# A change to a kernel

A Trainium2 kernel in raw Bass. Each change is traced through the code before it is run; then its result is given, and at the end why.

## The inputs

The reference program's inputs, by name, type and shape:

~~~text
x: float32 [8, 256, 256]
ctx_1024: float32 [8, 256, 256]
g_xattn: float32 [1]
g_ffn: float32 [1]
L0_xattn_Wq: float32 [256, 256]
L0_xattn_Wk: float32 [256, 256]
L0_xattn_Wv: float32 [256, 256]
L0_ffn_Wg: float32 [8, 256]
L0_ffn_W1: float32 [8, 512, 256]
L0_ffn_b1: float32 [8, 512]
L0_ffn_A1: float32 [8, 16, 256]
L0_ffn_B1: float32 [8, 512, 16]
L0_ffn_W2: float32 [8, 256, 512]
L0_ffn_b2: float32 [8, 256]
L0_ffn_A2: float32 [8, 16, 512]
L0_ffn_B2: float32 [8, 256, 16]
L0_ffn_W3: float32 [8, 512, 256]
L0_ffn_b3: float32 [8, 512]
L0_ffn_A3: float32 [8, 16, 256]
L0_ffn_B3: float32 [8, 512, 16]
~~~

## The kernel

This version passes the check below. Parts that the changes do not touch are left out, as marked.

~~~python
from contextlib import ExitStack
import numpy as np
import concourse.bass as bass
from concourse import mybir
F32 = mybir.dt.float32
F32R = mybir.dt.float32r
BF16 = mybir.dt.bfloat16
I32 = mybir.dt.int32
U32 = mybir.dt.uint32
ALU = mybir.AluOpType
ACT = mybir.ActivationFunctionType
AX = mybir.AxisListType.X
P = 128
B, S, D = 8, 256, 256
E, HID, R, K = 8, 512, 16, 2
TOK = B * S
NJ = TOK // P
CH = D // P
HC = HID // P
TPB = S // P
NT_SLOTS = TOK * K // P + E - 1
XBUF = 4
XRING = 3
KJ = K * NJ
JA = NJ - 2 * TPB
JB = NJ - JA
SPARE = JB + 1
NV = JA * K + E * SPARE
NA = NV - E * SPARE - E
KA, KB, KQ = K * JA, K * JB, 8
BRING = 4
BSLOT = (0, 1, 2, 0, 1, 3, 2, 0, 1, 3, 2, 0, 1, 3, 2, 0)
TURN = E // 2
FIXED = 6
SAFE = -(-(JA * P - (E - 1) * (P - 1)) // P)
EPS = 1e-5
GAMMA = 0.96875
KINDS = 3
WCOL = CH * HID
UNITS = 2 * KINDS
UC = WCOL // 2
LCOL = D + HID
LROWS = 3 * R
KEPT = 5
NSTAGE = 8
LAST_TWO = E * UNITS - 2
BCOL = 2 * HID + D
C_TRI, C_IOTA, C_SEG = 0, P, 2 * P
C_HI = 3 * P
C_TILE = C_HI + KJ
C_E = C_TILE + NT_SLOTS
C_P = C_E + E
C_PAD = C_P + 1
C_END = C_PAD + 1
def flamingo(nc, x, ctxT, wqkv, tables, mask, gates_in, w_all, lora, biases, wgT, ident_in, consts, out):
    xn2_d = nc.dram_tensor("xn2_rows", (TOK, D + K), F32, kind="Internal").ap()
    out_rows = out.rearrange("b s d -> (b s) d")
    lora_d = nc.dram_tensor("lora_parts", (E - KEPT, LROWS, KINDS * LCOL), F32, kind="Internal").ap()
    lora_rows = lora_d.rearrange("e (r a) c -> (e r) a c", a=3)
    whole = ExitStack()
    with whole:
        def sb(stack, name, shape, dt=F32):
            return stack.enter_context(nc.sbuf_tensor(name, shape, dt))
        def sem(name):
            return whole.enter_context(nc.semaphore(name))
        bank = [whole.enter_context(nc.psum_tensor(f"bank{i}", [P, 512], F32)) for i in range(8)]
        WH = sb(whole, "WH", [P, E * KINDS * WCOL], F32R)
        WL = sb(whole, "WL", [P, E * KINDS * WCOL], BF16)
# ... lines 69 to 109 left out
        LS = [sb(folds, f"LS{i}", [P, LCOL], F32R) for i in range(2)]
# ... lines 111 to 117 left out
        OHB = sb(late, "OHB", [P, K, E, JB], BF16); HB = sb(late, "HB", [P, E, NJ], BF16); HSB = sb(late, "HSB", [P, E, NJ], BF16)
        ZB = sb(late, "ZB", [P, E, JB]); PKB = sb(late, "PKB", [P, K, E, JB]); posB = sb(late, "posB", [P, K, JB])
        posiB = sb(late, "posiB", [P, KB], I32); sliB = sb(late, "sliB", [P, KB], I32); vliB = sb(late, "vliB", [P, KB], I32)
        slB = sb(late, "slB", [P, KB]); vlB = sb(late, "vlB", [P, KB])
        BSB = sb(late, "BSB", [P, KB, P], BF16)
        INB = sb(late, "INB", [P, KB, NV], BF16); ATB = sb(late, "ATB", [P, KB, NV], BF16); PPB = sb(late, "PPB", [P, KB, NV], BF16)
# ... lines 124 to 130 left out
        ETB = sb(late, "ETB", [1, NT_SLOTS - NA, E]); PVB = sb(late, "PVB", [1, NT_SLOTS - NA, E])
# ... lines 132 to 147 left out
        INA = sb(slots, "INA", [P, KA, NV], BF16); ATA = sb(slots, "ATA", [P, KA, NV], BF16); PPA = sb(slots, "PPA", [P, KA, NV], BF16)
        BSA = sb(slots, "BSA", [P, KA // KQ, P, KQ], BF16)
        slots.close()
        xh = [sb(tiles, f"xh{p}", [P, D], F32R) for p in range(2)]
        xl = [sb(tiles, f"xl{p}", [P, D], F32R) for p in range(2)]
        xb = [sb(tiles, f"xb{p}", [P, D], BF16) for p in range(2)]
        h1 = sb(tiles, "h1", [P, HID])
        g = sb(tiles, "g", [P, HID])
        gh = sb(tiles, "gh", [P, HID], F32R); gl = sb(tiles, "gl", [P, HID], F32R)
        gb = sb(tiles, "gb", [P, HID], BF16)
        ys = [sb(tiles, f"ys{p}", [P, D]) for p in range(2)]
        first = ExitStack()
        gidxA = sb(first, "gidxA", [P, NV], I32); sidxA = sb(first, "sidxA", [P, NV], U32)
        is1A = sb(first, "is1A", [P, NV]); is0A = sb(first, "is0A", [P, NV])
        valA = sb(first, "valA", [P, NV])
        BB = [sb(first, f"BB{r}", [P, BCOL]) for r in range(BRING)]
        first.close()
        BA = sb(tiles, "BA", [P, E, BCOL])
        tiles.close()
        gidxB, sidxB = cst[:, C_TRI:C_TRI + NV].bitcast(I32), cst[:, C_TRI + NV:C_TRI + 2 * NV].bitcast(U32)
        is1B, is0B = cst[:, C_SEG:C_SEG + NV], cst[:, C_SEG + NV:C_SEG + 2 * NV]
        s_waited = sem("s_waited")
        s_kw, s_ktab, s_vtab, s_tab, s_gin, s_cst = sem("s_kw"), sem("s_ktab"), sem("s_vtab"), sem("s_tab"), sem("s_gin"), sem("s_cst")
        s_xload, s_ctx = [sem(f"s_xload{r}") for r in range(XRING)], [sem(f"s_ctx{p}") for p in range(2)]
        s_stage = [sem(f"s_stage{i}") for i in range(NSTAGE)]
        s_lraw, s_lhi, s_lround = sem("s_lraw"), sem("s_lhi"), sem("s_lround")
        s_lstore = sem("s_lstore")
        s_lrest = [sem(f"s_lrest{i}") for i in (1, 2)]
        s_ls = [sem(f"s_ls{i}") for i in range(KINDS)]
        s_store, s_last = sem("s_store"), sem("s_last")
        s_eps, s_tg = sem("s_eps"), sem("s_tg")
        s_idle, s_lzero = sem("s_idle"), sem("s_lzero")
        s_unit, s_add, s_wh, s_wl = sem("s_unit"), sem("s_add"), sem("s_wh"), sem("s_wl")
        s_kproj, s_vproj, s_qproj = sem("s_kproj"), sem("s_vproj"), sem("s_qproj")
        s_krot, s_qrot, s_kT, s_qT, s_v = sem("s_krot"), sem("s_qrot"), sem("s_kT"), sem("s_qT"), sem("s_v")
        s_scores, s_ret, s_out, s_x2 = sem("s_scores"), sem("s_ret"), sem("s_out"), sem("s_x2")
        s_mv1, s_sd1, s_nm1, s_xn, s_xnTp, s_xnT = sem("s_mv1"), sem("s_sd1"), sem("s_nm1"), sem("s_xn"), sem("s_xnTp"), sem("s_xnT")
        s_mv2, s_sd2, s_nm2, s_xn2, s_xn2Tp, s_xn2T = (sem("s_mv2"), sem("s_sd2"), sem("s_nm2"), sem("s_xn2"), sem("s_xn2Tp"),
                                                 sem("s_xn2T"))
        s_logit, s_L = sem("s_logit"), sem("s_L")
        s_ln = sem("s_ln")
        s_top, s_two = sem("s_top"), sem("s_two")
        s_r = sem("s_r")
        s_bb, s_ba = [sem(f"s_bb{r}") for r in range(BRING)], [sem(f"s_ba{x}") for x in range(E)]
        s_h1b, s_h3b, s_b2g = sem("s_h1b"), sem("s_h3b"), sem("s_b2g")
        s_fixed, s_grid = sem("s_fixed"), sem("s_grid")
        s_oh, s_H, s_rank, s_slots = sem("s_oh"), sem("s_H"), sem("s_rank"), sem("s_slots")
        s_ind, s_bs, s_hi, s_pp = sem("s_ind"), sem("s_bs"), sem("s_hi"), sem("s_pp")
        s_rows, s_routed, s_eid, s_col = sem("s_rows"), sem("s_routed"), sem("s_eid"), sem("s_col")
        s_e2, s_dl, s_w = sem("s_e2"), sem("s_dl"), sem("s_w")
        s_gates, s_gates_d, s_g0, s_gs = sem("s_gates"), sem("s_gates_d"), sem("s_g0"), sem("s_gs")
        s_xg = [sem(f"s_xg{q}") for q in range(XBUF)]
        s_xT, s_xh, s_xl, s_xb = sem("s_xT"), sem("s_xh"), sem("s_xl"), sem("s_xb")
        s_h1, s_h3, s_silu, s_g = sem("s_h1"), sem("s_h3"), sem("s_silu"), sem("s_g")
        s_gT, s_gh, s_gl, s_gb = sem("s_gT"), sem("s_gh"), sem("s_gl"), sem("s_gb")
        s_y, s_ys = sem("s_y"), sem("s_ys")
        s_scat = [sem(f"s_scat{p}") for p in range(2)]
        block = whole.enter_context(nc.Block())
        pK, pQ, pV, pT, pS, pO = bank[:6]
        pW = bank[6:8]
        pL = pQ[:, 0:TPB * E]
        def batch_steps(step):
            for s in range(B):
                step(s, s % 2, s >= 1, s >= 2)
        def tile_steps(engine, step):
            for i in range(NT_SLOTS):
                step(i, i % XBUF, i == 0, i + 1 < NT_SLOTS)
        def half(s, u):
            return (s - u) // 2
        def pos_wait(eng, sm, val):
            if not isinstance(val, int) or val > 0:
                eng.wait_ge(sm, val)
        def stage_of(n):
            return n % NSTAGE if n < LAST_TWO else n - LAST_TWO
        def stage_loads(n):
            return n // NSTAGE + (1 if n < LAST_TWO else 2)
        def stage_last(n):
            return n - NSTAGE if n < LAST_TWO else n - UNITS
        def ls_of(s, kind):
            if s == E - 1 and kind == KINDS - 1:
                return 0, s * KINDS + 1
            return kind, (s - 1) * KINDS + kind + 1
        def bias_loads(i):
            return 16 * BSLOT[:i + 1].count(BSLOT[i])
        def settle(eng):
            eng.sem_inc(s_waited, 1)
        idle_x = tA[:].rearrange("p m t -> p (m t)").bitcast(BF16)
        lspace = lambda e: WH[:, e * KINDS * WCOL:e * KINDS * WCOL + KINDS * LCOL]
        lraw = lspace(KEPT - 1).bitcast(F32)
        lpart = [lspace(KEPT + i) for i in range(3)]
        lA = [(k * LCOL, k * LCOL + (D if k < 2 else HID)) for k in range(KINDS)]
        lB = [(lA[k][1], (k + 1) * LCOL) for k in range(KINDS)]
        spare_w = WH[:, (E - 1) * KINDS * WCOL:E * KINDS * WCOL]
        class carve:
            at = 0
        def spare(n, dt):
            words = -(-n * (2 if dt == BF16 else 4) // 32) * 8
            part = spare_w[:, carve.at:carve.at + words].bitcast(dt)
            carve.at += words
            return part[:, 0:n]
        trimA, onesA = spare(P, BF16), spare(P, BF16)
        OHA = spare(K * E * JA, BF16).rearrange("p (k e j) -> p k e j", k=K, e=E)
        HA, HSA = spare(E * NJ, BF16), spare(E * NJ, BF16)
        HA3 = HA.rearrange("p (e j) -> p e j", e=E)
        ZA = spare(E * JA, F32).rearrange("p (e j) -> p e j", e=E)
        PKA = spare(K * E * JA, F32).rearrange("p (k e j) -> p k e j", k=K, e=E)
        posA = spare(KA, F32).rearrange("p (k j) -> p k j", k=K)
        posiA, sliA, vliA = spare(KA, I32), spare(KA, I32), spare(KA, I32)
        slA, vlA = spare(KA, BF16), spare(KA, BF16)
        tiA, tsA, F9 = spare(E, I32), spare(E, I32), spare(E + 1, F32)
        c5 = spare(E, F32)
        cFA = spare(E, F32)
        ETA = spare(NA * E, F32).rearrange("p (i e) -> p i e", e=E)
        efA = spare(NA, F32)
        dlA, e2A, denA, waA, wbA = (spare(JA, F32) for _ in range(5))
        viA, gofA, nhA = spare(NV, I32), spare(NV, F32), spare(NV, F32)
        kj1 = spare(KJ, BF16)
        junk, junk2 = spare(1, F32), spare(1, F32)
        kjA = spare(KA * NV, BF16).rearrange("p (w v) -> p w v", v=NV)
        slots_x = last_low.rearrange("p (s w) -> p s w", w=KQ)
        w_dst = lambda t, e, m: t[:, bass.ds((e * UNITS + m) * UC, UC)]
        @block.sync
        def _(sp):
            def load_x(t):
                sp.dma_start(xs[t][:], x[t]).then_inc(s_xload[t], 16)
            def load_ctx(t, u):
                sp.dma_start(cx[u][:], ctxT[t]).then_inc(s_ctx[u], 16)
            def load_factors(s, u, kind):
                lb, before = ls_of(s, kind)
                pos_wait(sp, s_unit, 2 * before)
                cols = slice(kind * LCOL, (kind + 1) * LCOL)
                if s == 0:
                    sp.wait_ge(s_lzero, kind + 1)
                if s >= KEPT:
                    if s == KEPT and kind == 0:
                        sp.wait_ge(s_lstore, 3 * 16)
                    sp.dma_start(LS[lb][0:LROWS, :].bitcast(F32), lora_d[s - KEPT, :, cols]).then_inc(s_ls[lb], 3 * 16)
                    return
                for part in range(3):
                    if s == 0 and kind == 0:
                        if part == 0:
                            sp.wait_ge(s_lhi, 1)
                        else:
                            sp.wait_ge(s_lround, part)
                            sp.wait_ge(s_lrest[part - 1], KINDS)
                    sp.dma_start(LS[lb][part * R:(part + 1) * R, :].bitcast(F32), lpart[part][s * R:(s + 1) * R, cols].bitcast(F32)
                                 ).then_inc(s_ls[lb], 16)
            def load_weights(s, u, kind):
                for m in (2 * kind, 2 * kind + 1):
                    n = s * UNITS + m
                    pos_wait(sp, s_wl, stage_last(n) + 1)
                    b = stage_of(n)
                    sp.dma_start(stage[b][:, :], w_all[s, m]).then_inc(s_stage[b], 16)
            def load_units(s, u, kind):
                load_factors(s, u, kind)
                if s > 0:
                    load_weights(s, u, kind)
            load_x(0)
            sp.dma_start(cx[0][:], ctxT[0]).then_inc(s_ctx[0], 16)
            sp.dma_start(wq[:, 1], wqkv[:, 1]).then_inc(s_kw, 16)
            sp.dma_start(tab_k, tables[:, 2:4]).then_inc(s_ktab, 16)
            sp.dma_start(ident[:], ident_in).then_inc(s_vtab, 16)
            sp.dma_start(wq[:, 2], wqkv[:, 2]).then_inc(s_vtab, 16)
            sp.dma_start(lraw, lora).then_inc(s_lraw, 16)
            sp.dma_start(wq[:, 0], wqkv[:, 0]).then_inc(s_tab, 16)
            sp.dma_start(tab_q[:], tables[:, 0:2]).then_inc(s_tab, 16)
            sp.dma_start(msk, mask).then_inc(s_tab, 16)
            sp.dma_start(wg[:], wgT).then_inc(s_tab, 16)
            load_x(1)
            load_ctx(1, 1)
            sp.dma_start(cst[:], consts).then_inc(s_cst, 16)
            for kind in range(KINDS):
                load_weights(0, 0, kind)
            for s in range(E - 1):
                for kind in range(KINDS):
                    load_units(s, s % 2, kind)
            def load_biases(i):
                r = BSLOT[i]
                if i == 0:
                    sp.wait_ge(s_eid, 1)
                e = sp.value_load(eid[0:1, i:i + 1], min_val=0, max_val=E - 1)
                if i == 0:
                    sp.wait_ge(s_scores, B)
                elif i == 1:
                    sp.wait_ge(s_out, B)
                    sp.wait_ge(s_xg[0], 16)
                elif i == 2:
                    sp.wait_ge(s_xg[2], 16)
                    sp.wait_ge(s_x2, B)
                    sp.wait_ge(s_last, 16)
                    sp.wait_ge(s_xn2, B)
                elif i < 5:
                    sp.wait_ge(s_h3b, i - 2)
                    sp.wait_ge(s_b2g, i - 2)
                elif i == 5:
                    sp.wait_ge(s_logit, B)
                    sp.wait_ge(s_store, 32 * B - 16)
                else:
                    sp.wait_ge(s_h3b, i - BRING + 1)
                    sp.wait_ge(s_b2g, i - BRING + 1)
                if i == 4:
                    sp.wait_ge(s_scat[0], 16)
                if i > BRING:
                    sp.wait_ge(s_scat[(i - BRING - 1) % 2], 16 * ((i - BRING - 1) // 2 + 1))
                sp.dma_start(BB[r][:], biases[bass.ds(e, 1), :].to_broadcast([P, BCOL])).then_inc(s_bb[r], 16)
            load_units(E - 1, 1, 0)
            load_factors(E - 1, 1, 1)
            load_biases(0)
            sp.wait_ge(s_x2, B)
            sp.dma_start(out_rows[(B - 1) * S:B * S, 0:D].rearrange("(t p) d -> p t d", p=P), x2[:]).then_inc(s_last, 16)
            load_biases(1)
            load_weights(E - 1, 1, 1)
            load_units(E - 1, 1, 2)
            for i in range(2, NA):
                load_biases(i)
            for ex in range(E):
                i = NA + ex
                if ex == 0:
                    sp.wait_ge(s_eid, 2)
                    sp.wait_ge(s_routed, 2)
                    sp.wait_ge(s_gates_d, 32)
                    sp.wait_ge(s_h3b, NA - 2)
                    sp.wait_ge(s_b2g, NA - 2)
                if ex == E - TURN:
                    sp.wait_ge(s_h3b, NA)
                    sp.wait_ge(s_b2g, NA)
                sp.wait_ge(s_scat[(i - BRING - 1) % 2], 16 * ((i - BRING - 1) // 2 + 1))
                sp.dma_start(BA[:, (ex + TURN) % E, :], biases[ex:ex + 1, :].to_broadcast([P, BCOL])).then_inc(s_ba[ex], 16)
            sp.wait_ge(s_scat[0], 16 * ((NT_SLOTS + 1) // 2))
            sp.wait_ge(s_scat[1], 16 * (NT_SLOTS // 2))
        @block.tensor
        def _(pe):
            def keep_clock(n, src, dst=pW[0]):
                for _ in range(n):
                    nc.tensor.matmul(dst[:, :], src[:, 0:P], src[:, 0:512], start=True, stop=True)
            pe.wait_ge(s_idle, 1)
            keep_clock(12, idle_x)
            pe.wait_ge(s_kw, 16)
            def unit(s, u, m):
                kind, n = m // 2, s * UNITS + m
                lb, before = ls_of(s, kind)
                if m % 2 == 0:
                    pe.wait_ge(s_ls[lb], 3 * 16 * (s + 1 if lb == kind else E + 1))
                pos_wait(pe, s_add, n - 1)
                L = LS[lb]
                if kind < 2:
                    c = m % 2
                    last = nc.tensor.matmul(pW[m % 2][:, :], L[:, c * P:(c + 1) * P], L[:, D:LCOL], start=True, stop=True)
                else:
                    for h in range(2):
                        c = 2 * (m % 2) + h
                        last = nc.tensor.matmul(pW[m % 2][:, h * D:(h + 1) * D], L[:, c * P:(c + 1) * P], L[:, HID:LCOL],
                                                start=True, stop=True)
                last.then_inc(s_unit, 1)
            def transposes(src, sig, dst=pT):
                for t in range(TPB):
                    for c in range(CH):
                        last = nc.tensor.transpose(dst[:, c * S + t * P:c * S + (t + 1) * P], src[:, t, c * P:(c + 1) * P],
                                                   ident[:])
                last.then_inc(sig, 1)
            def scores(s):
                pe.wait_ge(s_kT, 2 * s)
                pe.wait_ge(s_qT, 2 * s)
                for kb in range(TPB):
                    o, n = kb * S, S - kb * P
                    for m in range(2):
                        last = nc.tensor.matmul(pS[:, o:o + n], kT[:, m, kb * P:(kb + 1) * P], qT[:, m, kb * P:S],
                                                start=(m == 0), stop=(m == 1))
                last.then_inc(s_scores, 1)
            def logits(b, dst):
                pe.wait_ge(s_xn2T, b + 1)
                pos_wait(pe, s_L, b)
                for t in range(TPB):
                    for c in range(CH):
                        last = nc.tensor.matmul(dst[:, t * E:(t + 1) * E], xn2T[:, c, t * P:(t + 1) * P], wg[:, c, :],
                                                start=(c == 0), stop=(c == CH - 1))
                last.then_inc(s_logit, 1)
            def attend(s, vv):
                pe.wait_ge(s_ret, s)
                pe.wait_ge(s_v, s)
                pos_wait(pe, s_x2, s - 1)
                nc.tensor.matmul(pO[:, 0:D], ret[:, 0:P], vv[:, 0, :], start=True, stop=True)
                nc.tensor.matmul(pO[:, D:2 * D], ret[:, P:2 * P], vv[:, 0, :], start=True, stop=False)
                nc.tensor.matmul(pO[:, D:2 * D], ret[:, 2 * P:3 * P], vv[:, 1, :], start=False, stop=True
                                 ).then_inc(s_out, 1)
            def step(s, u, two, three):
                def units(*ms):
                    if two:
                        for m in ms:
                            unit(s - 1, 1 - u, m)
                pe.wait_ge(s_ctx[u], 16 * (half(s, u) + 1))
                pos_wait(pe, s_krot, s)
                for m in range(2):
                    for c in range(CH):
                        last = nc.tensor.matmul(pK[:, m * S:(m + 1) * S], wq[:, 1, c, m * P:(m + 1) * P], cx[u][:, c, :],
                                                start=(c == 0), stop=(c == CH - 1))
                last.then_inc(s_kproj, 1)
                if three:
                    pe.wait_ge(s_xn2, s - 1)
                    transposes(xn2, s_xn2Tp)
                if two:
                    scores(s)
                units(0, 1)
                if three:
                    pe.wait_ge(s_qrot, s)
                    logits(s - 2, pL)
                if two:
                    attend(s, v[1 - u])
                else:
                    pe.wait_ge(s_vtab, 2 * 16)
                if three:
                    pe.wait_ge(s_xn2T, s - 1)
                pe.wait_ge(s_xn, s + 1)
                transposes(xn, s_xnTp)
                units(2, 3)
                if not two:
                    pe.wait_ge(s_tab, 4 * 16)
                pe.wait_ge(s_xnT, s + 1)
                pos_wait(pe, s_qrot, s)
                pos_wait(pe, s_L, s - 1)
                for m in range(2):
                    for c in range(CH):
                        last = nc.tensor.matmul(pQ[:, m * S:(m + 1) * S], wq[:, 0, c, m * P:(m + 1) * P], xnT[:, c, :],
                                                start=(c == 0), stop=(c == CH - 1))
                last.then_inc(s_qproj, 1)
                pos_wait(pe, s_v, s)
                for t in range(TPB):
                    for c in range(CH):
                        last = nc.tensor.matmul(pV[:, t * D:(t + 1) * D], cx[u][:, c, t * P:(t + 1) * P], wq[:, 2, c, :],
                                                start=(c == 0), stop=(c == CH - 1))
                last.then_inc(s_vproj, 1)
                if s == B - 1:
                    ranks(1, pK, trimA, onesA, HA, HSA)
                units(4, 5)
            def ranks(n, dst, tri, ones, H, HS):
                pe.wait_ge(s_krot, B)
                pe.wait_ge(s_H, n)
                nc.tensor.matmul(dst[:, 0:P], tri, H, start=True, stop=False)
                nc.tensor.matmul(dst[:, 0:P], ones, HS, start=False, stop=True).then_inc(s_rank, 1)
            batch_steps(step)
            pe.wait_ge(s_xn2, B - 1)
            transposes(xn2, s_xn2Tp)
            scores(B)
            pe.wait_ge(s_qrot, B)
            logits(B - 2, pL)
            for c in range(KA // KQ):
                pe.wait_ge(s_hi, c + 1)
                pe.wait_ge(s_pp, c + 1)
                pe.wait_ge(s_bs, c + 1)
                for w in range(KQ):
                    kj = c * KQ + w
                    nc.tensor.matmul(pK[:, P:P + NV], BSA[:, c, :, w], ATA[:, kj, :], start=(kj == 0), stop=False)
                    last = nc.tensor.matmul(pK[:, P:P + NV], BSA[:, c, :, w], PPA[:, kj, :], start=False, stop=(kj == KA - 1))
                last.then_inc(s_slots, 1)
            attend(B, v[1])
            unit(E - 1, 1, 0)
            unit(E - 1, 1, 1)
            keep_clock(5, WL, pS)
            pX, pH1, pH3, pG, pY = bank[0], bank[1], bank[2], bank[3], bank[4]
            def x_transposes(i, q):
                pe.wait_ge(s_xg[q], 16 * ((i - q) // XBUF + 1))
                if i > 0:
                    pe.wait_ge(s_xh, i)
                    pe.wait_ge(s_xb, i)
                    pe.wait_ge(s_xl, i)
                for c in range(CH):
                    last = nc.tensor.transpose(pX[:, c * P:(c + 1) * P], xg[q][:, c * P:(c + 1) * P], ident[:])
                last.then_inc(s_xT, 1)
            def up(dst, i, p, e, kind, sig):
                pos_wait(pe, s_h1b if kind == 0 else s_h3b, i)
                for part, (lhs, W, ready) in enumerate(((xh, WH, s_xh), (xl, WH, s_xl), (xb, WL, s_xb))):
                    if kind == 0:
                        pe.wait_ge(ready, i + 1)
                    for c in range(CH):
                        last = nc.tensor.matmul(dst[:, :], lhs[p][:, c * P:(c + 1) * P],
                                                W[:, bass.ds(e * (UNITS * UC) + (2 * kind + c) * UC, HID)],
                                                start=(part == 0 and c == 0), stop=(part == 2 and c == CH - 1))
                last.then_inc(sig, 1)
            def g_transposes(i):
                pe.wait_ge(s_g, i + 1)
                for c in range(HC):
                    last = nc.tensor.transpose(pG[:, c * P:(c + 1) * P], g[:, c * P:(c + 1) * P], ident[:])
                last.then_inc(s_gT, 1)
            def down(i, e):
                pos_wait(pe, s_ys, i)
                for part, (lhs, W, ready) in enumerate(((gh, WH, s_gh), (gl, WH, s_gl), (gb, WL, s_gb))):
                    pe.wait_ge(ready, i + 1)
                    for c in range(HC):
                        last = nc.tensor.matmul(pY[:, 0:D], lhs[:, c * P:(c + 1) * P],
                                                W[:, bass.ds(e * (UNITS * UC) + 4 * UC + c * D, D)],
                                                start=(part == 0 and c == 0), stop=(part == 2 and c == HC - 1))
                last.then_inc(s_y, 1)
            regs = [pe.alloc_register(f"expert{q}") for q in range(XBUF)]
            def expert(q):
                return pe.snap(regs[q], min_val=0, max_val=E - 1)
            def read_expert(i, q):
                if i in (0, NA):
                    pe.wait_ge(s_eid, 1 if i < NA else 2)
                pe.reg_load(regs[q], eid[0:1, i:i + 1])
            def tile(i, q, first, more):
                p = q % 2
                up(pH1, i, p, expert(q), 0, s_h1)
                if not first:
                    g_transposes(i - 1)
                if more:
                    x_transposes(i + 1, (q + 1) % XBUF)
                if first:
                    pe.wait_ge(s_wl, (E - 2) * UNITS + 4)
                up(pH3, i, p, expert(q), 1, s_h3)
                if more:
                    read_expert(i + 1, (q + 1) % XBUF)
                if not first:
                    if i == 1:
                        pe.wait_ge(s_wl, (E - 1) * UNITS)
                    down(i - 1, expert((q - 1) % XBUF))
                if i == 0:
                    unit(E - 1, 1, 2)
                    unit(E - 1, 1, 3)
                if i == 1:
                    unit(E - 1, 1, 4)
                    unit(E - 1, 1, 5)
                    pe.wait_ge(s_xn2, B)
                    transposes(xn2, s_xn2Tp, pO)
                if i == 2:
                    logits(B - 1, pO)
                if i == 4:
                    pe.wait_ge(s_top, 2 * B)
# ... lines 575 to 594 left out
        def _(act):
# ... lines 596 to 599 left out
            def store_factors(part):
                act.wait_ge(s_lhi, 1)
                if part > 0:
                    act.wait_ge(s_lround, part)
                    act.wait_ge(s_lrest[part - 1], KINDS)
                act.dma_start(lora_rows[:, part, :], lpart[part][KEPT * R:E * R, :].bitcast(F32)).then_inc(s_lstore, 16)
            def round_factors():
                act.wait_ge(s_lraw, 16)
                nc.scalar.activation(lpart[0], lraw, ACT.Copy).then_inc(s_lhi, 1)
            def pair_factors():
                for part, cols in ((1, lB), (2, lA)):
                    for a, b in cols:
                        last = nc.scalar.activation(lpart[part][:, a:b], lraw[:, a:b], ACT.Copy)
                    last.then_inc(s_lround, 1)
            def weight_hi(s, u, m):
                act.wait_ge(s_add, s * UNITS + m + 1)
                nc.scalar.activation(w_dst(WH, s, m), stage[stage_of(s * UNITS + m)][:, :], ACT.Copy).then_inc(s_wh, 1)
            def normal(src, rs, nm, dst, sig):
                for t in range(TPB):
                    last = nc.scalar.activation(dst[:, t, :], src[:, t, :], ACT.Identity, scale=rs[:, t:t + 1],
                                                bias=nm[:, t:t + 1])
                last.then_inc(sig, 1)
            def first_two(b):
                act.wait_ge(s_top, 2 * b + 2)
                nc.scalar.activation(M2[:, b * TPB:(b + 1) * TPB, :], M8[:, :, 0:K], ACT.Copy).then_inc(s_two, 1)
                nc.scalar.activation(idxf[:, :, b * TPB:(b + 1) * TPB], I8[:, :, 0:K].rearrange("p t k -> p k t"), ACT.Copy
                                     ).then_inc(s_two, 1)
            def copy_xn2T(src):
                nc.scalar.activation(xn2T[:].rearrange("p c t -> p (c t)"), src[:, :], ACT.Copy).then_inc(s_xn2T, 1)
            def next_batch(t, u):
                r = t % XRING
                pos_wait(act, s_x2, t - XRING + 1)
                act.dma_start(xs[r][:] if r < 2 else xs[r], x[t]).then_inc(s_xload[r], 16)
                act.dma_start(cx[u][:], ctxT[t]).then_inc(s_ctx[u], 16)
            def store_rows(b):
                rows = bass.ds(b * S, S)
                act.wait_ge(s_x2, b + 1)
                act.wait_ge(s_xn2, b + 1)
                if b < B - 1:
                    act.dma_start(out_rows[rows, 0:D].rearrange("(t p) d -> p t d", p=P), x2[:]).then_inc(s_store, 16)
                act.dma_start(xn2_d[rows, 0:D].rearrange("(t p) d -> p t d", p=P), xn2[:]).then_inc(s_store, 16)
            def deviation(b):
                act.wait_ge(s_mv2, b + 1)
                nc.scalar.activation(sd2[:], mv2[:, :, 1], ACT.Sqrt, bias=eps_t[:]).then_inc(s_sd2, 1)
            def gates(n, wa, wb, j0, j1):
                act.wait_ge(s_w, n + 1)
                for k, w in enumerate((wa, wb)):
                    nc.scalar.activation(gate[:, j0:j1, k], w, ACT.Copy, scale=tg[:, 1:2]).then_inc(s_gates, 1)
                act.wait_ge(s_gates, K * n)
                act.dma_start(xn2_d[j0 * P:j1 * P, D:D + K].rearrange("(j p) k -> p j k", p=P), gate[:, j0:j1, :]
                              ).then_inc(s_gates_d, 16)
# ... lines 651 to 720 left out
            def x_parts(i, p):
                act.wait_ge(s_xT, i + 1)
                pos_wait(act, s_h3, i - 1)
                nc.scalar.activation(xh[p][:], pX[:, 0:D], ACT.Copy).then_inc(s_xh, 1)
                nc.scalar.activation(xb[p][:], pX[:, 0:D], ACT.Copy).then_inc(s_xb, 1)
            def g_high(i):
                act.wait_ge(s_gT, i + 1)
                pos_wait(act, s_y, i)
                nc.scalar.activation(gh[:], pG[:, :], ACT.Copy).then_inc(s_gh, 1)
            def g_short(i):
                act.wait_ge(s_gh, i + 1)
                nc.scalar.activation(gb[:], gh[:].bitcast(F32), ACT.Copy).then_inc(s_gb, 1)
            def first_gate(i, q, v):
                act.wait_ge(s_xg[q], 16 * ((i - q) // XBUF + 1))
                pos_wait(act, s_gs, i)
                is0 = is0A if i < NA else is0B
                nc.scalar.activation(g0, is0[:, bass.ds(v, 1)], ACT.Copy, scale=xg[q][:, D:D + 1]).then_inc(s_g0, 1)
            def both_gates(i, q, v):
                is1 = is1A if i < NA else is1B
                act.wait_ge(s_g0, i + 1)
                pos_wait(act, s_ys, i - XBUF + 1)
                nc.scalar.activation(gs[q], is1[:, bass.ds(v, 1)], ACT.Identity, scale=xg[q][:, D + 1:D + 2], bias=g0
                                     ).then_inc(s_gs, 1)
            places = [None, None]
            def read_places(i):
                if i == 0:
                    act.wait_ge(s_routed, 1)
                if i == NA:
                    act.wait_ge(s_routed, 2)
                    act.wait_ge(s_eid, 2)
                places[0] = act.value_load(vid[0:1, i:i + 1], min_val=0, max_val=NV - 1)
                if i > NA:
                    places[1] = act.value_load(bid[0:1, i - 1:i], min_val=0, max_val=E - 1)
            def scaled_bias(i, q, at):
# ... lines 755 to 763 left out
                if i >= 2:
                    act.wait_ge(s_scat[p], 16 * half(i, p))
                nc.scalar.activation(ys[p][:], b2, ACT.Copy, scale=gs[q]).then_inc(s_b2g, 1)
            def tile(i, q, first, more):
# ... lines 768 to 821 left out
        def _(pool):
            def weight_lo(s, u, m):
                pool.wait_ge(s_wh, s * UNITS + m + 1)
                nc.gpsimd.tensor_tensor(w_dst(WL, s, m), stage[stage_of(s * UNITS + m)][:, :], w_dst(WH, s, m).bitcast(F32),
                                        ALU.subtract).then_inc(s_wl, 1)
            def rotated(dst, sig):
                nc.gpsimd.tensor_tensor(dst[:, 0, :], tA[:, 0, :], tB[:, 1, :], ALU.subtract).then_inc(sig, 1)
                nc.gpsimd.tensor_tensor(dst[:, 1, :], tA[:, 1, :], tB[:, 0, :], ALU.add).then_inc(sig, 1)
# ... lines 830 to 854 left out
            def place(i):
                return pool.value_load(vid[0:1, i:i + 1], min_val=0, max_val=NV - 1)
            def one_column(dst, src, i, v):
                nc.gpsimd.tensor_copy(dst[:, i:i + 1], src[:, bass.ds(v, 1)]).then_inc(s_col, 1)
                column[0] += 1
                pool.wait_ge(s_col, column[0])
# ... lines 861 to 880 left out
            def scatter(i):
# ... lines 882 to 888 left out
                else:
                    pool.wait_ge(s_scat[1 - p], 16 * ((i + p) // 2))
                pool.wait_ge(s_ys, i + 1)
                nc.gpsimd.indirect_dma_start(out=out_rows, out_offset=bass.IndirectOffsetOnAxis(ap=cols[:, i:i + 1], axis=0),
                                             in_=ys[p][:], in_offset=None, bounds_check=TOK - 1,
                                             oob_is_err=False, compute_op=ALU.add).then_inc(s_scat[p], 16)
            pool.wait_ge(s_eid, 1)
            v1 = place(1)
# ... lines 897 to 913 left out
        def _(dve):
            def add(s, u, m):
                n = s * UNITS + m
                b = stage_of(n)
                dve.wait_ge(s_unit, n + 1)
                dve.wait_ge(s_stage[b], 16 * stage_loads(n))
                nc.vector.tensor_tensor(stage[b][:, :], pW[m % 2][:, :], stage[b][:, :], ALU.add).then_inc(s_add, 1)
            def rotate(bankt, which, row, sig=None):
                dst = (tA, tB)[row]
                t = (tab_k if which == 2 else tab_q)[:, row, :].unsqueeze(1).to_broadcast([P, 2, S])
                last = nc.vector.tensor_tensor(dst[:], bankt[:, :].rearrange("p (m t) -> p m t", m=2), t, ALU.mult)
                if sig is not None:
                    last.then_inc(sig, 1)
            norms = [0]
            def sums(src, st):
                for t in range(TPB):
                    last = nc.vector.bn_stats(st[:, t, :], src[:, t, :])
                last.then_inc(s_ln, 1)
                norms[0] += 1
                return norms[0]
            def variance(st, mv, sig, n):
                dve.wait_ge(s_ln, n)
                for t in range(TPB):
                    last = nc.vector.bn_aggr(mv[:, t, :], st[:, t, :])
                last.then_inc(sig, 1)
            def scale(sd, rs):
                nc.vector.reciprocal(rs[:], sd[:]).then_inc(s_ln, 1)
                norms[0] += 1
                return norms[0]
            def shift(mv, rs, nm, sig, n):
                dve.wait_ge(s_ln, n)
                for t in range(TPB):
                    last = nc.vector.tensor_scalar(nm[:, t:t + 1], mv[:, t, 0:1], rs[:, t:t + 1], -1.0, ALU.mult, ALU.mult)
                last.then_inc(sig, 1)
# ... lines 948 to 953 left out
            def factor_rests():
                dve.wait_ge(s_lhi, 1)
                for part, a, b in [(1, a, b) for a, b in lA] + [(2, *lB[0])]:
                    nc.vector.tensor_tensor(lpart[part][:, a:b], lraw[:, a:b], lpart[0][:, a:b].bitcast(F32), ALU.subtract
                                            ).then_inc(s_lrest[part - 1], 1)
            early_sums = [0]
            def row_maxima(b, src):
                dve.wait_ge(s_logit, b + 1)
                nc.vector.tensor_copy(L8[:], src[:, 0:TPB * E].rearrange("p (t e) -> p t e", t=TPB)).then_inc(s_L, 1)
            def sorted_eight(b):
                dve.wait_ge(s_L, b + 1)
                pos_wait(dve, s_two, 2 * b)
                for t in range(TPB):
                    last = nc.vector.max(M8[:, t, :], L8[:, t, :])
                last.then_inc(s_top, 1)
            def indices(b):
                dve.wait_ge(s_top, 2 * b + 1)
                for t in range(TPB):
                    last = nc.vector.max_index(I8[:, t, :], M8[:, t, :], L8[:, t, :])
                last.then_inc(s_top, 1)
            def masked(s):
                dve.wait_ge(s_scores, s)
                pos_wait(dve, s_out, s - 1)
                nc.vector.tensor_tensor(ret[:, 0:2 * P], pS[:, 0:2 * P], msk, ALU.mult)
                nc.vector.tensor_tensor(ret[:, 2 * P:3 * P], pS[:, 2 * P:3 * P], msk[:, 0:P], ALU.mult).then_inc(s_ret, 1)
            def residual(s, src):
                pos_wait(dve, s_store, 32 * (s - 1))
                dve.wait_ge(s_out, s)
                nc.vector.scalar_tensor_tensor(x2[:].rearrange("p t d -> p (t d)"), pO[:, :], tg[:, 0:1],
                                               src[:, :, :].rearrange("p t d -> p (t d)"), ALU.mult, ALU.add
                                               ).then_inc(s_x2, 1)
            col = lambda c, n: cst[:, c:c + n]
            def early_counts():
                dve.wait_ge(s_fixed, FIXED)
                dve.wait_ge(s_two, 2 * (B - 2))
                nc.vector.tensor_tensor(OHA, col(C_E, E).unsqueeze(1).unsqueeze(3).to_broadcast([P, K, E, JA]),
                                        idxf[:, :, 0:JA].unsqueeze(2).to_broadcast([P, K, E, JA]), ALU.is_equal).then_inc(s_oh, 1)
                dve.wait_ge(s_oh, 1)
                nc.vector.tensor_tensor(HA3[:, :, 0:JA], OHA[:, 0], OHA[:, 1], ALU.add).then_inc(s_oh, 1)
                dve.wait_ge(s_oh, 2)
                nc.vector.tensor_tensor_scan(HSA, col(C_SEG, P), HA, 0.0, ALU.mult, ALU.add).then_inc(s_H, 1)
# ... lines 995 to 1046 left out
            def then(ins):
                done[0] += 1
                ins.then_inc(s_r, 1)
                dve.wait_ge(s_r, done[0])
            def pair_gates(n, e2, den, wa, wb):
                dve.wait_ge(s_e2, 2 * n)
                then(nc.vector.reciprocal(wa, den))
                nc.vector.tensor_tensor(wb, e2, wa, ALU.mult).then_inc(s_w, 1)
            def beside(chained, other):
                done[0] += 1
                chained.then_inc(s_r, 1)
                other()
                dve.wait_ge(s_r, done[0])
            dve.wait_ge(s_rank, 1)
            R = pK[:, 0:P].rearrange("p (e j) -> p e j", e=E)
# ... lines 1062 to 1098 left out
            def row_numbers(vi, gidx, src):
                then(nc.vector.tensor_scalar(vi, src, float(2 * TOK - P), None, ALU.add))
                nc.vector.tensor_scalar(gidx, vi, TOK - 1, None, ALU.bitwise_and).then_inc(s_rows, 1)
            def row_kinds(n, val, gidx, gof, nh, sidx, is0, is1):
                dve.wait_ge(s_rows, n)
                nc.vector.tensor_copy(gof, gidx)
                then(nc.vector.tensor_scalar(nh, val, P - 0.5, None, ALU.is_lt))
                nc.vector.scalar_tensor_tensor(sidx, nh, col(C_PAD, 1), gof, ALU.mult, ALU.add)
                then(nc.vector.tensor_scalar(is1, val, TOK + P - 0.5, None, ALU.is_ge))
                nc.vector.scalar_tensor_tensor(is0, val, P - 0.5, is1, ALU.is_ge, ALU.subtract).then_inc(s_routed, 1)
# ... lines 1109 to 1136 left out
            RB = pO[:, 0:P].rearrange("p (e j) -> p e j", e=E)
            def late_places():
                dve.wait_ge(s_rank, 2)
                nc.vector.tensor_scalar(tiB[:], RB[0:1, :, NJ - 1], float(P - 1), None, ALU.add)
                then(nc.vector.scalar_tensor_tensor(ZB[:], base9[:, 0:E].unsqueeze(2).to_broadcast([P, E, JB]), float(P),
                                                    RB[:, :, 1:JB + 1], ALU.mult, ALU.add))
                then(nc.vector.tensor_tensor(PKB[:], OHB[:], ZB[:].unsqueeze(1).to_broadcast([P, K, E, JB]), ALU.mult))
                then(nc.vector.reduce_sum(posB[:], PKB[:].rearrange("p k e j -> p k j e"), axis=AX))
            def late_slots():
                then(nc.vector.tensor_copy(posiB[:], posB[:].rearrange("p k j -> p (k j)")))
                nc.vector.tensor_scalar(vliB[:], posiB[:], 7, None, ALU.arith_shift_right)
                then(nc.vector.tensor_scalar(sliB[:], posiB[:], P - 1, None, ALU.bitwise_and))
                nc.vector.tensor_copy(vlB[:], vliB[:])
                then(nc.vector.tensor_copy(slB[:], sliB[:]))
            def late_rows():
                nc.vector.tensor_tensor(INB[:], cst[:, C_IOTA:C_IOTA + NV].unsqueeze(1).to_broadcast([P, KB, NV]),
                                        vlB[:].unsqueeze(2).to_broadcast([P, KB, NV]), ALU.is_equal).then_inc(s_ind, 1)
                dve.wait_ge(s_ind, KA // KQ + 1)
                kjv = kjB[:].rearrange("p k j -> p (k j)").unsqueeze(2).to_broadcast([P, KB, NV])
                nc.vector.tensor_tensor(ATB[:], INB[:], kjv, ALU.mult).then_inc(s_hi, 1)
            def late_columns():
                nc.vector.tensor_tensor(BSB[:], cst[:, C_IOTA:C_IOTA + P].unsqueeze(1).to_broadcast([P, KB, P]),
                                        slB[:].unsqueeze(2).to_broadcast([P, KB, P]), ALU.is_equal).then_inc(s_bs, 1)
            def late_totals():
                then(nc.vector.tensor_scalar(tsB[:], tiB[:], 7, None, ALU.arith_shift_right))
                nc.vector.tensor_copy(ntB[:], tsB[:])
                nc.vector.memset(cF9[:, 0:1], 0.0)
                then(nc.vector.tensor_tensor(cF9[:, 1:E + 1], base9[0:1, 1:E + 1], c5B[:], ALU.subtract))
                then(nc.vector.tensor_scalar(tk9[:], cF9[:], float(NA), None, ALU.min))
                then(nc.vector.tensor_tensor(tk[:], tk9[:, 1:E + 1], tk9[:, 0:E], ALU.subtract))
                then(nc.vector.tensor_tensor(nb[:], ntB[:], tk[:], ALU.subtract))
                then(nc.vector.tensor_scalar(nb[:], nb[:], 1.0, None, ALU.max))
                then(nc.vector.tensor_tensor_scan(cB[:], one9[0:1, 0:E], nb[:], 0.0, ALU.mult, ALU.add))
            def late_shifts():
                nc.vector.tensor_tensor(d1[:], base9[0:1, 0:E], tk[:], ALU.add)
                then(nc.vector.tensor_tensor(cBx[:], cB[:], nb[:], ALU.subtract))
                then(nc.vector.tensor_tensor(dD[:], d1[:], cBx[:], ALU.subtract))
                then(nc.vector.tensor_tensor(dE[:, 0:E - 1], dD[:, 1:E], dD[:, 0:E - 1], ALU.subtract))
                then(nc.vector.tensor_tensor(ETB[:], tile_row[:, 0:NT_SLOTS - NA].unsqueeze(2).to_broadcast([1, NT_SLOTS - NA, E]),
                                             cB[:].unsqueeze(1).to_broadcast([1, NT_SLOTS - NA, E]), ALU.is_ge))
            def late_tiles():
                nc.vector.tensor_tensor(PVB[:, :, 0:E - 1], ETB[:, :, 0:E - 1],
                                        dE[:, 0:E - 1].unsqueeze(1).to_broadcast([1, NT_SLOTS - NA, E - 1]), ALU.mult)
                then(nc.vector.reduce_sum(efB[:], ETB[:], axis=AX))
                then(nc.vector.reduce_sum(rvB[:], PVB[:, :, 0:E - 1], axis=AX))
                then(nc.vector.tensor_scalar(eid[:, NA:NT_SLOTS], efB[:], float(E - 1), None, ALU.min))
                nc.vector.tensor_scalar(bfB[:], eid[:, NA:NT_SLOTS], float(TURN), None, ALU.add)
                then(nc.vector.scalar_tensor_tensor(vfB[:], rvB[:], dD[:, 0:1], tile_row[:, 0:NT_SLOTS - NA], ALU.add, ALU.add))
                nc.vector.tensor_scalar(bid[:, NA:NT_SLOTS], bfB[:], E - 1, None, ALU.bitwise_and)
                nc.vector.tensor_scalar(vid[:, NA:NT_SLOTS], vfB[:], float(NV - 1), None, ALU.min).then_inc(s_eid, 1)
            def late_values():
                dve.wait_ge(s_slots, KA // KQ + 1)
                then(nc.vector.tensor_tensor(valB[:], pW[0][:, 0:NV], valA[:], ALU.add))
                row_numbers(viB[:], gidxB, valB[:])
# ... lines 1191 to 1236 left out
            def x_rest(i, p):
                dve.wait_ge(s_xh, i + 1)
                dve.wait_ge(s_xb, i + 1)
                nc.vector.tensor_tensor(xl[p][:], pX[:, 0:D], xh[p][:].bitcast(F32), ALU.subtract).then_inc(s_xl, 1)
            def g_rest(i):
                dve.wait_ge(s_gh, i + 1)
                nc.vector.tensor_tensor(gl[:], pG[:, :], gh[:].bitcast(F32), ALU.subtract).then_inc(s_gl, 1)
            def biased(dst, src, i, x, kind, ready, sig):
                dve.wait_ge(ready, i + 1)
                cols_of = slice(kind * HID, (kind + 1) * HID)
                b = BB[BSLOT[i]][:, cols_of] if i < NA else BA[:, bass.ds(x, 1), cols_of].rearrange("p o h -> p (o h)")
                nc.vector.tensor_tensor(dst[:], src[:, :], b, ALU.add).then_inc(sig, 1)
            def product(i, x):
                biased(g, pH3, i, x, 1, s_h3, s_h3b)
                dve.wait_ge(s_silu, i + 1)
                dve.wait_ge(s_h3b, i + 1)
                nc.vector.tensor_tensor(g[:], g[:], h1[:], ALU.mult).then_inc(s_g, 1)
            def result(i, q):
                p = q % 2
                dve.wait_ge(s_y, i + 1)
                dve.wait_ge(s_b2g, i + 1)
                nc.vector.scalar_tensor_tensor(ys[p][:], pY[:, 0:D], gs[q], ys[p][:], ALU.mult, ALU.add).then_inc(s_ys, 1)
# ... lines 1259 to 1296 left out
def routing_constants():
    c = np.zeros((P, C_END), np.float32)
    p = np.arange(P)
    c[:, C_TRI:C_TRI + P] = p[:, None] < p[None, :]
    c[:, C_IOTA:C_IOTA + P] = p[None, :]
    c[:, C_SEG:C_SEG + P] = (p % NJ != 0)[None, :]
    c[:, C_HI:C_HI + KJ] = np.arange(KJ)[None, :]
    c[:, C_TILE:C_TILE + NT_SLOTS] = np.arange(NT_SLOTS)[None, :]
    c[:, C_E:C_E + E] = np.arange(E)[None, :]
    c[:, C_P] = p
    c[:, C_PAD] = TOK + p
    return c
def kernel(**inputs):
# ... lines 1310 to 1338 left out
    args = [nc.dram_tensor(k, v.shape, mybir.dt.from_np(v.dtype), kind="ExternalInput").ap() for k, v in arrays.items()]
    out = nc.dram_tensor("out", (B, S, D), F32, kind="ExternalOutput").ap()
# ... lines 1341 to 1344 left out
~~~

## The check

Each version is built for the chip and then run in the instruction-level simulator with its race detector on. The run must end, and the outputs must be finite and agree with the reference within bounds. A version can fail by a data race, a semaphore race, a deadlock, NaN or inf, wrong values, a read of memory that it has not written, or a refusal by the build. The simulator fills memory that was never written with NaN and refuses most reads of bytes that still belong to an earlier tile.

## Change 1, to the kernel above

~~~diff
--- before.py
+++ after.py
@@ -348,7 +348,7 @@
                 if i == 4:
                     sp.wait_ge(s_scat[0], 16)
                 if i > BRING:
-                    sp.wait_ge(s_scat[(i - BRING - 1) % 2], 16 * ((i - BRING - 1) // 2 + 1))
+                    sp.wait_ge(s_xl, i)
                 sp.dma_start(BB[r][:], biases[bass.ds(e, 1), :].to_broadcast([P, BCOL])).then_inc(s_bb[r], 16)
             load_units(E - 1, 1, 0)
             load_factors(E - 1, 1, 1)
@@ -371,7 +371,8 @@
                 if ex == E - TURN:
                     sp.wait_ge(s_h3b, NA)
                     sp.wait_ge(s_b2g, NA)
-                sp.wait_ge(s_scat[(i - BRING - 1) % 2], 16 * ((i - BRING - 1) // 2 + 1))
+                    sp.wait_ge(s_scat[1], 16 * (NA // 2))
+                sp.wait_ge(s_xl, i)
                 sp.dma_start(BA[:, (ex + TURN) % E, :], biases[ex:ex + 1, :].to_broadcast([P, BCOL])).then_inc(s_ba[ex], 16)
             sp.wait_ge(s_scat[0], 16 * ((NT_SLOTS + 1) // 2))
             sp.wait_ge(s_scat[1], 16 * (NT_SLOTS // 2))
~~~

### Trace

1. The diff, in order.
 - Hunk 1, `load_biases`, `i > BRING`: the SP wait on `s_scat[(i-5)%2]` becomes `s_xl >= i`, before the DMA into `BB[BSLOT[i]]` that signals `s_bb[r]`.
 - Hunk 2, `BA` loop, `i = NA + ex`: the same replacement before the DMA into `BA[:, (ex+4)%8]`. At `ex == E - TURN` an explicit `s_scat[1] >= 16 * (NA // 2)` is added.
 - No buffer, shape or operand changes.

2. Constants: TOK=2048, NJ=16, JA=12, KA=24, NV=24+40=64, NA=64-40-8=16, NT_SLOTS=32+7=39, BCOL=1280 (5120 bytes).

3. What did hunk 1 remove? At i=5 the old wait was `s_scat[0] >= 16` (tile 0). At i=6 it was `s_scat[1] >= 16`, and at i=15 `s_scat[0] >= 96` (tile 10). For i=5, load 4 has already waited for `s_scat[0] >= 16` on this queue, so the first use of slot 3 loses nothing. Its `s_logit` and `s_store >= 240` waits stay.

4. Can a `BB` slot be overwritten while it is being read? BSLOT gives: i=6 slot 2 (last tile 2), i=7 slot 0 (tile 3), i=8 slot 1 (tile 4), i=9 slot 3 (tile 5), i=15 slot 0 (tile 11). The distance is always 4. The kept waits are `s_h3b >= i-3` and `s_b2g >= i-3`: 3 at i=6 covers tile 2, and 12 at i=15 covers tile 11. The h1 bias read is on the same Vector queue, which the Trainium skill calls strict FIFO, with the next op held until the pipe empties ("VectorE: DVE Perf Modes"). `scatter` reads `ys` and `cols`, not `BB`. The old wait was on the scatter of tile i-5, and the kept waits cover tile i-4 by themselves, so slot reuse did not depend on it. Slot reuse is ordered.

5. `BA` overlay. The `first` stack holds five 256-byte arrays (1280 bytes) and four 5120-byte slots, 21760 in all. `BA` starts at the same base. ex=0 goes to index 4, bytes 20480 to 25600, which meets `BB[3]` (16640 to 21760). `BB[3]` was last used by tile 13; `s_h3b >= 14` and `s_b2g >= 14` cover that. ex=1..3 fill indices 5..7, above `BB`. Older data there would belong to earlier phases; the exact layout is left out. The kept `s_eid 2`, `s_routed 2`, `s_gates_d 32` follow the late routing reads, and load 5 followed the stores and logits.

6. ex=4..7 overwrite indices 0..3, bytes 0 to 20480: `gidxA`, `sidxA`, `is1A`, `is0A`, `valA` and `BB`. Does anything still read `sidxA` for tile 15? Old wait at i=20: `s_scat[1] >= 16*(15//2+1) = 128`. New explicit wait: `16 * (16//2) = 128`, the same value. Tile 15 is the eighth odd scatter. The printed branch makes a scatter with p=1 wait for `s_scat[0] >= 16*((15+1)//2) = 128`, so tile 14 is included. `one_column` waits on `s_col` after each copy, so the index copies precede their indirect DMAs. `is0A`/`is1A` reads feed `gs`, needed before `s_b2g` reaches 16; `valA` is read before `s_routed` 2. This is the spot where plain removal would have exposed data, and it is retained.

7. Is `s_xl` a sound counter? Only `x_rest` increments it, by 1, on the Vector queue. PE already waits on it. It is never cleared in printed lines. A second waiter does not alter it.

8. Can the new wait close a cycle? Load i needs `x_rest(i-1)`. That needs `x_transposes(i-1)`, which PE issues in tile i-2, after `up(pH1, i-2)` and `g_transposes(i-3)`. The latter needs `product(i-3)` and so bias i-3.
 - i=5: `x_rest(4)`, PE tile 3, needs bias 2.
 - i=16: `x_rest(15)`, PE tile 14.
 - i=23: `x_rest(22)`, PE tile 21, and 23 < 39.

 Bias i is first consumed by tile i, later than all of these. The Vector `step` order, `late_experts` and the waits on `s_ba` in `scaled_bias` are left out. A hidden wait for a bias two tiles ahead would deadlock, but no printed line demands one.

9. Could two loads share a completion semaphore in flight? `s_bb[r]` is reused after tile i-4 consumed its load, by the step 4 waits. Each `s_ba[ex]` has one load. All `load_weights` calls precede `load_biases(2)` on SP, so a later bias wait cannot block the weights.

10. Weighing: the removed waits were redundant for slot reuse, and the one that guards the index arrays is restated with the same value. The riskiest new access is the `BA` write at ex=4 over `sidxA`, closed by `s_scat[1] >= 128`. The remaining doubt is the hidden order of the `s_ba` waits and the memory under `BA` indices 5..7. The forecast is a pass.

Verdict before the run: it passes the check (chance of passing: 84 in 100).

### Result

The version passed the check. It also gave the right result on a Trainium2 chip.

## Why change 1 passed

A near version failed with a data race:

~~~text
RaceCondition: Single-core race (core 0)
WRITE(BA) without proper synchronization with prior op READ(sidxA) which is Pool instruction #162, but this WRITE is only synchronized with Pool instructions through #160. The current op is SDMA packets on HWDGE queue of SP (qSPDynamicHW) engines 0,1,2,3,4,5,6,7,8,9,10,11,12,13,14,15 (#137 on engine 0).
Prior Instruction I-9557 :  PL TensorCopy out=[dt.uint32@cols_set+15:[[39, 128], [1, 1]]] in=[dt.uint32@sidxA_set:R[Pool_tmp_9560][[64, 128], [1, 1]]]  update:S[s_col]++1
[cut]
~~~

From that version to this one:

~~~diff
--- before.py
+++ after.py
@@ -372,4 +372,5 @@
                     sp.wait_ge(s_h3b, NA)
                     sp.wait_ge(s_b2g, NA)
+                    sp.wait_ge(s_scat[1], 16 * (NA // 2))
                 sp.wait_ge(s_xl, i)
                 sp.dma_start(BA[:, (ex + TURN) % E, :], biases[ex:ex + 1, :].to_broadcast([P, BCOL])).then_inc(s_ba[ex], 16)
~~~

The danger is at `ex == E - TURN`. There the DMA goes into `BA` index 0, bytes 0 to 5120 of the memory that held `gidxA`, `sidxA`, `is1A`, `is0A`, `valA` and `BB[0]`. Pool still copies scatter indices from `sidxA` for the tiles below NA = 16.

`sp.wait_ge(s_xl, i)` at i = 20 only says that Vector finished `x_rest(19)`. It says nothing of Pool's later index copy for tile 15.

The added `sp.wait_ge(s_scat[1], 16 * (NA // 2))` waits for 128, the eighth odd scatter, which is tile 15. That scatter reads `cols[:, i:i + 1]`. `one_column` waits on `s_col` after each copy, so the copy is complete before the scatter is issued. The removed wait at i = 20 had the same value.

The near version lacks only this line. Its message names the pair: WRITE(BA) against READ(sidxA), a copy into `cols` at offset 15, Pool #162, while the write was ordered only through #160.

The deciding rule, from the message and the code, is that SP must be ordered after the last Pool read of the overlaid bytes.

In `BB` the kept `s_h3b` and `s_b2g` waits at i - 3 cover the slot's previous tile, i - 4, for i from 6 on. The near version on a chip: not run.

The trace in hindsight. Step 6 decided it: 128 before and after, tile 15, `sidxA`. A first slip, in step 9: "`s_bb[r]` is reused after tile i-4 consumed its load". At i = 3 and i = 4 the slot's previous tile is i-3 (tiles 0 and 1), covered by `s_h3b` and `s_b2g` at i-2; the conclusion stands. Step 8 left open the Vector order and the `s_ba` waits in left-out lines, and the run shows no deadlock. Step 5 left open what lies under `BA` indices 5 to 7, and the race detector reported nothing there. Step 4 relied on the h1 bias read preceding the h3 one, an order set in left-out lines. Its citation was also a slip: the Vector page adds that a next op that is not held starts earlier, and strict FIFO is stated on the TensorE and PSUM pages; the queue order that the step needs still stands.

To carry over. When a per-load wait on a late consumer is replaced by one on an earlier stage, find each buffer overlaid on the destination and check that a remaining wait covers its last reader, here Pool's copy from `sidxA` for tile 15.
